# A change to a kernel

A Trainium2 kernel in raw Bass. Each change is traced through the code before it is run; then its result is given, and at the end why.

## The inputs

From the reference program:

~~~python
kernel_name = 'mk_gnn_preln_d2_gnn_r8_18cc71'
~~~

The reference program's inputs, by name, type and shape:

~~~text
x: float32 [6250, 64]
src: int32 [206250]
dst: int32 [206250]
edge_attr_128: float32 [206250, 128]
edge_attr_64: float32 [206250, 64]
L0_gnn_W1: float32 [128, 64]
L0_gnn_b1: float32 [64]
L0_gnn_W2: float32 [64, 64]
L0_gnn_b2: float32 [64]
L0_gnn_W3: float32 [64, 64]
L0_gnn_b3: float32 [64]
L1_gnn_W_lin: float32 [128, 128]
L1_gnn_b_lin: float32 [128]
L1_gnn_W_out: float32 [64, 128]
L1_gnn_b_out: float32 [64]
~~~

## The kernel

This version passes the check below. Parts that the changes do not touch are left out, as marked.

~~~python
import concourse.bass as bass
from concourse import mybir
from contextlib import ExitStack
P = 128
NODES, EDGES = 6250, 206250
C = 64
RBF = 128
K = 26
CHUNKS = 62
T = K * CHUNKS
EDGES_PAD = P * T
NB = 49
# ... lines 13 to 16 left out
ROW = 496
# ... lines 18 to 25 left out
END_SECTIONS = [(0, 8), (8, 16), (16, 24), (24, 32), (32, 40), (40, 44), (44, 48), (48, NB)]
QUADS = [(b, min(b + 4, NB)) for b in range(0, NB, 4)]
# ... lines 28 to 33 stand in the diff
BANK = 512
assert EDGES <= EDGES_PAD and NODES < NODES_PAD and RP * RC * ROW == EDGES_PAD
assert 2 <= LAG < GROUPS
assert K2 * CHUNKS2 == T and CHUNKS2 % 2 == 0 and CB * (K2 + 1) == BANK
assert CHUNKS % 2 == 0 and ROW < BANK and TURNS * WB == NB and 2 * WB <= PAIR_G and TURNS + 1 < CHUNKS // 2 - 1
fp32 = mybir.dt.float32
bf16 = mybir.dt.bfloat16
i32 = mybir.dt.int32
ALU = mybir.AluOpType
ACT = mybir.ActivationFunctionType
AX = mybir.AxisListType
def section_of(b, sections=SECTIONS):
    return [b0 <= b < b1 for b0, b1 in sections].index(True)
class Chain:
    def __init__(self, eng, sem):
        self.eng, self.sem, self.n = eng, sem, 0
    def step(self, ins):
        self.n += 1
        ins.then_inc(self.sem, 1)
        return self.n
    def then_wait(self, ins):
        self.eng.wait_ge(self.sem, self.step(ins))
# ... lines 56 to 63 left out
def over_channels(ap, n=C):
    return ap.unsqueeze(1).to_broadcast([ap.shape[0], n, ap.shape[1]])
def over_last(ap, n=C):
    return ap.unsqueeze(2).to_broadcast([ap.shape[0], ap.shape[1], n])
def flat(ap):
    return ap.rearrange("p c t -> p (c t)")
# ... lines 70 to 80 left out
def setup_phase(nc, d, s, m):
    with ExitStack() as ctx:
        sb = lambda name, shape, dt=fp32: ctx.enter_context(nc.sbuf_tensor(name, shape, dt))
# ... lines 84 to 88 left out
        def _(sp):
            x_rows = d.x.rearrange("(p b) c -> p b c", b=NB)
            for n, (b0, b1) in enumerate(SETUP_SECTIONS):
# ... lines 92 to 99 left out
            for n, (b0, b1) in enumerate(SETUP_SECTIONS):
# ... lines 101 to 104 left out
        def _(pool):
            nc.gpsimd.iota(m.node_i[:, :], [[1, NB]], base=0, channel_multiplier=NB).then_inc(s.iota_ready, 1)
# ... lines 107 to 112 stand in the diff
            act.dma_start(m.sources[:, :], d.src_rows).then_inc(s.sources_in, 16)
            act.dma_start(m.w2_raw[:, :], d.W2).then_inc(s.w_in, 16)
            act.dma_start(m.b1_raw[:, :], d.b1.rearrange("(c o) -> c o", o=1)).then_inc(s.w_in, 16)
            act.dma_start(m.b23_f[:, 0:C], d.b2.unsqueeze(0).to_broadcast([3, C])).then_inc(s.w_in, 16)
            act.dma_start(m.b23_f[:, C:2 * C], d.b3.unsqueeze(0).to_broadcast([3, C])).then_inc(s.w_in, 16)
# ... lines 118 to 122 left out
            for n, (b0, b1) in enumerate(SETUP_SECTIONS):
# ... lines 124 to 128 left out
        def _(dve):
# ... lines 130 to 132 left out
            def centre(n):
# ... lines 134 to 136 left out
                ch.then_wait(nc.vector.tensor_reduce(mean, m.x[:, b0:b1, :], AX.X, ALU.add))
                ch.then_wait(nc.vector.tensor_scalar(mean, mean, 1.0 / C, None, ALU.mult))
                nc.vector.tensor_tensor(xc[:, b0:b1, :], m.x[:, b0:b1, :], over_last(mean), ALU.subtract).then_inc(s.xc1_ready, 1)
            def spread(n):
                b0, b1 = SETUP_SECTIONS[n]
                var = stat[:, NB + b0:NB + b1]
                dve.wait_ge(s.sq1_ready, n + 1)
                ch.then_wait(nc.vector.tensor_reduce(var, sq[:, b0:b1, :], AX.X, ALU.add))
                nc.vector.tensor_scalar(var, var, 1.0 / C, EPS, ALU.mult, ALU.add).then_inc(s.var1_ready, 1)
# ... lines 146 to 150 left out
            spread(0)
            centre(2)
            finish(0)
            spread(1)
            finish(1)
            spread(2)
# ... lines 157 to 163 stand in the diff
    dve.wait_ge(s.dst_in, 16)
    ch.then_wait(nc.vector.tensor_copy(m.early.dst_f[:, :], m.early.dst_i[:, :]))
    ch.then_wait(nc.vector.tensor_tensor(m.same[:, :], m.early.dst_f[:, 1:T + 1], m.early.dst_f[:, 0:T], ALU.is_equal))
    ch.step(nc.vector.tensor_copy(m.d0[:, :], m.early.dst_f[:, 1:2]))
    ch.step(nc.vector.tensor_copy(m.d0_i[:, :], m.early.dst_i[:, 1:2]))
    ch.then_wait(nc.vector.tensor_tensor(m.link[:, :], m.early.dst_f[:, 1:2], m.early.dst_f[:, T:T + 1], ALU.is_equal))
    ch.then_wait(nc.vector.tensor_tensor(m.link[:, :], m.link[:, :], m.same[:, 0:1], ALU.mult))
    dve.wait_ge(s.w_in, 80)
    ch.step(nc.vector.tensor_scalar(m.w1h[:, :], m.w1_raw[:, :], 0.5, None, ALU.mult))
    ch.step(nc.vector.tensor_scalar(m.b1h[:, :], m.b1_raw[:, :], 0.5, None, ALU.mult))
    dve.wait_ge(s.w3_in, 16)
    ch.step(nc.vector.tensor_scalar(m.w23[0:C, 0:C], m.w2_raw[:, :], 2.0, None, ALU.mult))
    ch.then_wait(nc.vector.tensor_copy(m.b23_hi[:, :], m.b23_f[:, :]))
    ch.then_wait(nc.vector.tensor_tensor(m.b23_r[:, :], m.b23_f[:, :], m.b23_hi[:, :], ALU.subtract))
    ch.then_wait(nc.vector.tensor_copy(m.b23_mid[:, :], m.b23_r[:, :]))
    ch.then_wait(nc.vector.tensor_tensor(m.b23_r[:, :], m.b23_r[:, :], m.b23_mid[:, :], ALU.subtract))
    ch.then_wait(nc.vector.tensor_copy(m.b23_lo[:, :], m.b23_r[:, :]))
    ch.then_wait(nc.vector.tensor_scalar(m.b23_s[:, :], m.b23_hi[:, :], m.ident[0:3, 0:1], None, ALU.mult))
    for part, r in ((m.b23_mid, 1), (m.b23_lo, 2)):
        ch.then_wait(nc.vector.scalar_tensor_tensor(m.b23_s[:, :], part[:, :], m.ident[0:3, r:r + 1], m.b23_s[:, :],
# ... lines 184 to 187 left out
    nc.vector.tensor_scalar(m.first[:, :], m.early.dst_f[:, 1:T + 1], m.d0[:, 0:1], None, ALU.is_equal).then_inc(s.prepared, 1)
    ends = m.early.ends[:, :]
    ch.then_wait(nc.vector.tensor_tensor(ends, m.early.dst_f[:, T + 1:T + 2], m.d0[:, :], ALU.not_equal))
    ch.then_wait(nc.vector.tensor_tensor(ends, ends, m.same[:, 0:1], ALU.mult))
    ch.then_wait(nc.vector.scalar_tensor_tensor(m.carried[:, :], m.d0[:, :], 1.0, ends, ALU.add, ALU.mult))
    ch.then_wait(nc.vector.tensor_scalar(m.carried[:, :], m.carried[:, :], -1.0, None, ALU.add))
def search_table(nc, dve, s, m):
    ch = Chain(dve, s.table_dve)
# ... lines 196 to 206 left out
def sum_phase(nc, d, s, m):
    with ExitStack() as ctx:
        sb = lambda name, shape, dt=fp32: ctx.enter_context(nc.sbuf_tensor(name, shape, dt))
        pb = lambda name, shape: ctx.enter_context(nc.psum_tensor(name, shape, fp32))
# ... lines 211 to 214 left out
        rows = sb("rows1", [P, K, C])
        g = [sb(f"h_src{q}", [P, K, C]) for q in range(2)]
        idx = [sb(f"idx1_{q}", [P, K], i32) for q in range(2)]
        mask = [sb(f"mask1_{q}", [P, C, K + 1]) for q in range(2)]
        msg = sb("msg", [P, C, K + 1])
        run = sb("run", [P, C, K + 1])
# ... lines 221 to 230 left out
        tail_ps, link_ps = turned[:, 0:P], turned[:, P:2 * P]
        carry_ps = pb("carry_ps", [P, BANK])[:, 0:C]
# ... lines 233 to 240 left out
        def _(sp):
# ... lines 242 to 255 left out
            def store(k):
                sp.wait_ge(s.rows1_ready, k + 1)
                sp.dma_start(s1_rows[:, bass.ds(k * K, K), :], rows[:, :, :]).then_inc(s.rows1_stored, 16)
# ... lines 259 to 300 left out
        def _(pe):
# ... lines 302 to 309 left out
            def messages(i, j, first):
# ... lines 311 to 318 left out
                for t in range(n):
                    col = (j % GROUPS) * GC + t * P
                    nc.tensor.matmul(out[:, t, :], spef[q][:, col:col + P], m.w23[:, :], start=(t == 0), stop=False,
                                     skip_group_check=True)
                nc.tensor.matmul(out[:, 0:n, :].rearrange("p t c -> p (t c)"), m.bias_ones[:, :], m.bias_rows[:, 0:n * 2 * C],
                                 start=False, stop=True, skip_group_check=True).then_inc(s.hw_ready, 1)
            def search(w, b, first):
# ... lines 326 to 329 left out
                for c in range(RC):
                    for part in (m.early.table_hi, m.early.table_lo):
                        last = nc.tensor.matmul(found[b % 2][:, 0:ROW + 1], below[:, c, b * P:(b + 1) * P], part[:, c, :],
                                                start=(c == 0 and part is m.early.table_hi), stop=(c == RC - 1 and part is m.early.table_lo))
                last.then_inc(s.found_ready[b % 2], 1)
            def pair(i, first, searching=False, first_turn=False):
                for j in range(PAIR_G):
                    hidden(i, j, first)
                    if j >= LAG - 1:
                        messages(i, j - LAG + 1, first)
                    elif not first:
                        messages(i - 1, j - LAG + 1 + PAIR_G, False)
                    if searching and j % 2 == 0:
                        search(i - 1, j // 2, first_turn)
# ... lines 344 to 359 left out
        def _(act):
# ... lines 361 to 367 left out
            def spread_mask(k, q, first):
                if not first:
                    act.wait_ge(s.scan1_ready, k - 1)
                nc.scalar.copy(mask[q][:, :, 1:], over_channels(m.same[:, bass.ds(k * K, K)])).then_inc(s.mask1_ready, 1)
            def to_rows(k, first):
                act.wait_ge(s.scan1_ready, k + 1)
                if not first:
                    act.wait_ge(s.rows1_stored, 16 * k)
                nc.scalar.copy(rows[:, :, :], run[:, :, 1:].rearrange("p c t -> p t c")).then_inc(s.rows1_ready, 1)
            def pair(i, first, last):
                for j in range(PAIR_G):
                    softplus(i, j)
                    q = j // GROUPS
                    if j % GROUPS == LAG - 1 and not (first and q == 0):
                        to_rows(i * 2 + q - 1, first)
                    if j == LAG:
                        spread_mask(i * 2 + 1, 1, first)
                    if j == GROUPS + LAG and not last:
                        spread_mask(i * 2 + 2, 0, False)
# ... lines 387 to 403 left out
        def _(dve):
# ... lines 405 to 478 left out
            def pair(i, first, searching=False, first_turn=False, last=False):
                for j in range(PAIR_G):
                    if searching and j == 0:
                        below_nodes(i - 1, first_turn)
                    clamp(i, j)
                    if searching and j % 2 == 0 and 0 < j // 2 <= WB:
                        count_edges(i - 1, j // 2 - 1)
                    if j >= 1:
                        softplus_max(i, j - 1, first)
                    elif not first:
                        softplus_max(i - 1, PAIR_G - 1, False)
                    if j >= LAG:
                        message(i, j - LAG, first, last and j - LAG >= GROUPS)
                    elif not first:
                        message(i - 1, j - LAG + PAIR_G, False)
                if searching:
                    for b in range((PAIR_G + 1) // 2 - 1, WB):
                        count_edges(i - 1, b)
# ... lines 497 to 518 left out
def node_phase(nc, d, s, m):
    with ExitStack() as ctx:
        sb = lambda name, shape, dt=fp32: ctx.enter_context(nc.sbuf_tensor(name, shape, dt))
        pb = lambda name, shape: ctx.enter_context(nc.psum_tensor(name, shape, fp32))
# ... lines 523 to 564 left out
        def _(act):
            def output_half(u):
                c0, c1 = QUADS[u]
                act.wait_ge(s.ho_ready, u + 1)
                for b in range(c0, c1):
                    last = nc.scalar.activation(ho[:, b, :], car[u % 2][:, (b - c0) * C:(b - c0 + 1) * C], ACT.Copy, scale=m.has[:, b:b + 1])
# ... lines 571 to 590 left out
        def _(pe):
            pe.wait_ge(s.wab_in, 64)
            def turn_quad(u):
# ... lines 594 to 597 left out
                for b in range(b0, b1):
                    last = nc.tensor.transpose(turn[u % 2][:, (b - b0) * P:(b - b0 + 1) * P], h2[:, b, :], m.ident[:, :])
                last.then_inc(s.turned2, 1)
            def product(u):
# ... lines 602 to 608 left out
                for b in range(b0, b1):
                    at = (b - b0) * P
                    last = nc.tensor.matmul(ab[u % 2][:, at:at + P], h2t[u % 2][:, at:at + P], wab[:, :], start=True, stop=True)
                last.then_inc(s.ab_ready, 1)
                for b in range(b0, b1):
                    at = b - b0
                    last = nc.tensor.matmul(car[u % 2][:, at * C:(at + 1) * C], h2t[u % 2][0:C, at * P:(at + 1) * P], wo2[:, :],
                                            start=True, stop=True)
                last.then_inc(s.ho_ready, 1)
            def carried(u):
# ... lines 619 to 622 left out
                for b in range(b0, b1):
                    last = nc.tensor.matmul(ring[u % 4][:, (b - b0) * (C + 1):(b - b0 + 1) * (C + 1)], ends[:, b, :], m.carry1[:, :],
# ... lines 625 to 635 left out
        def _(dve):
# ... lines 637 to 640 left out
            def normalise(n):
                b0, b1 = SECTIONS[n]
                part = slice(b0, b1)
# ... lines 644 to 661 left out
            dve.sem_inc(s.ends_ready, 1)
            for u, (b0, b1) in enumerate(QUADS):
                dve.wait_ge(s.car1_ready, u + 1)
                quad = ring[u % 4][:, 0:(b1 - b0) * (C + 1)].rearrange("p (b c) -> p b c", c=C + 1)
                ch.step(nc.vector.tensor_tensor(m.x[:, b0:b1, :], m.x[:, b0:b1, :], quad[:, :, 0:C], ALU.add))
                ch.step(nc.vector.tensor_scalar(m.keep[:, b0:b1], quad[:, :, C], -1.0, 1.0, ALU.mult, ALU.add))
                dve.wait_ge(s.node_dve, ch.n)
                dve.sem_inc(s.car1_used, 1)
            normalise(0)
            for n, (b0, b1) in enumerate(SECTIONS):
# ... lines 672 to 678 left out
            ch.step(nc.vector.tensor_tensor(m.keep2[:, :], m.keep[:, :], m.has[:, :], ALU.mult))
            dve.wait_ge(s.node_dve, ch.n)
def softmax_phase(nc, d, s, m):
    with ExitStack() as ctx:
# ... lines 683 to 707 stand in the diff
        mm, e_car = sb("mm", [P, C]), sb("e_car", [P, C])
        carry = sb("carry2", [P, 3, C])
# ... lines 710 to 725 stand in the diff
            load_b(1)
# ... lines 727 to 786 stand in the diff
            exp_of(w_old[:, :], 1)
            exp_of(w_new[:, :], 2)
            exp_of(m.fix[:, 0, :], 3)
            exp_of(e_car[:, :], 4)
# ... lines 791 to 882 stand in the diff
            ch.then_wait(nc.vector.tensor_tensor_scan(open_t[:, 0, 1:], tl[:, 3, :], tl[:, 0, :], 0.0, ALU.mult, ALU.max))
            ch.then_wait(nc.vector.tensor_tensor(w_old[:, :], open_t[:, 0, 0:P], open_t[:, 0, 1:], ALU.subtract))
            nc.vector.tensor_scalar(w_old[:, :], w_old[:, :], 0.0, None, ALU.min).then_inc(s.exp_asked, 1)
            nc.vector.tensor_tensor(w_new[:, :], tl[:, 0, :], open_t[:, 0, 1:], ALU.subtract).then_inc(s.exp_asked, 1)
            dve.wait_ge(s.exp_answered, 2)
            ch.then_wait(nc.vector.tensor_tensor(w_old[:, :], w_old[:, :], tl[:, 3, :], ALU.mult))
            for r in (1, 2):
                ch.then_wait(nc.vector.tensor_tensor(tl[:, r, :], tl[:, r, :], w_new[:, :], ALU.mult))
                ins = nc.vector.tensor_tensor_scan(open_t[:, r, 1:], w_old[:, :], tl[:, r, :], 0.0, ALU.mult, ALU.add)
                if r == 1:
                    ch.then_wait(ins)
                else:
# ... lines 895 to 900 stand in the diff
            dve.wait_ge(s.exp_answered, 4)
            nc.vector.tensor_tensor(m.fix[:, 1:3, :], carry[:, 1:3, :], e_car[:, :].unsqueeze(1).to_broadcast([P, 2, C]),
                                    ALU.mult).then_inc(s.fix_ready, 1)
        @block.tensor
        def _(pe):
            pe.wait_ge(s.open_row_in, 16)
            nc.tensor.transpose(open_ps[0:C, 0:P], open_row[:, C:2 * C], m.ident[:, :]).then_inc(s.open_turned, 1)
# ... lines 908 to 929 stand in the diff
            nc.tensor.transpose(tail_ps[:, 3, :], m.link[:, 0:1].to_broadcast([P, C]), m.ident[:, :]).then_inc(s.tail2_turned, 1)
            pe.wait_ge(s.open2_ready, 1)
            for r in range(3):
                last = nc.tensor.transpose(carry_ps[:, r, :], open_t[:, r, 0:P], m.ident[0:C, 0:C])
            last.then_inc(s.carry2_turned, 1)
def end_phase(nc, d, s, m):
    with ExitStack() as ctx:
        sb = lambda name, shape, dt=fp32: ctx.enter_context(nc.sbuf_tensor(name, shape, dt))
        pb = lambda name, shape: ctx.enter_context(nc.psum_tensor(name, shape, fp32))
# ... lines 939 to 944 left out
        nft = [sb(f"nft{q}", [C, BANK]) for q in range(2)]
        turn = [pb(f"turn3_{q}", [P, BANK]) for q in range(2)]
        prod = [pb(f"prod{q}", [P, BANK]) for q in range(2)]
        car = [pb(f"car2_{q}", [P, BANK]) for q in range(4)]
# ... lines 949 to 964 left out
        def _(pe):
# ... lines 966 to 968 left out
            def carried(u):
# ... lines 970 to 972 left out
                for b in range(b0, b1):
                    last = nc.tensor.matmul(car[u % 4][:, (b - b0) * C:(b - b0 + 1) * C], ends[:, b, :], m.fix[:, 0, :], start=True, stop=True)
# ... lines 975 to 977 left out
                for b in range(b0, b1):
                    last = nc.tensor.matmul(turn[u % 2][:, (b - b0) * 2 * C:(b - b0 + 1) * 2 * C], ends[:, b, :],
                                            m.fix[:, 1:3, :].rearrange("p r c -> p (r c)"), start=True, stop=True)
                last.then_inc(s.addend_ready, 1)
            def turn_quad(u):
# ... lines 983 to 988 left out
                for b in range(b0, b1):
                    last = nc.tensor.transpose(turn[u % 2][0:C, (b - b0) * P:(b - b0 + 1) * P], nf[:, b, :], m.ident[:, :])
                last.then_inc(s.turned3, 1)
            def product(u):
# ... lines 993 to 996 left out
                for b in range(b0, b1):
                    last = nc.tensor.matmul(prod[u % 2][:, (b - b0) * C:(b - b0 + 1) * C],
# ... lines 999 to 1028 left out
        def _(dve):
# ... lines 1030 to 1042 left out
            def divide(n):
                b0, b1 = END_SECTIONS[n]
                own = agg[:, b0:b1, :]
# ... lines 1046 to 1051 left out
            def results(n):
                for u in quads_of(n, END_SECTIONS):
                    b0, b1 = QUADS[u]
                    dve.wait_ge(s.prod_ready, u + 1)
                    nc.vector.tensor_tensor(res[:, b0:b1, :], prod[u % 2][:, 0:(b1 - b0) * C].rearrange("p (b c) -> p b c", c=C),
                                            m.x[:, b0:b1, :], ALU.add).then_inc(s.res_ready, 1)
# ... lines 1058 to 1066 left out
class Semaphores:
    def __init__(self, sem):
# ... lines 1069 to 1077 left out
        self.b_open_ready = sem("b_open_ready")
        self.open_row_in = sem("open_row_in")
# ... lines 1080 to 1088 stand in the diff
        self.factor_ready = sem("factor_ready")
        self.factor_out = sem("factor_out")
# ... lines 1091 to 1140 left out
        self.vct_ready = sem("vct_ready")
        self.v_in = sem("v_in")
        self.mx_ready = sem("mx_ready")
        self.rows2_ready = sem("rows2_ready")
        self.rows2_stored = sem("rows2_stored")
        self.q_ready = sem("q_ready")
        self.w_ready = sem("w_ready")
        self.mask2_ready = sem("mask2_ready")
        self.b_ready = sem("b_ready")
        self.arg_ready = sem("arg_ready")
        self.step_ready = sem("step_ready")
        self.pw_ready = sem("pw_ready")
        self.wt_ready = sem("wt_ready")
        self.sums_ready = sem("sums_ready")
        self.den_copied = sem("den_copied")
        self.num_copied = sem("num_copied")
        self.mask2_zero = sem("mask2_zero")
# ... lines 1158 to 1164 stand in the diff
        self.bo_in = sem("bo_in")
        self.res_ready = sem("res_ready")
# ... lines 1167 to 1180 left out
        self.iota_ready = sem("iota_ready")
# ... lines 1182 to 1184 left out
        self.step_raw = sem("step_raw")
        self.zeros_ready = sem("zeros_ready")
# ... lines 1187 to 1193 stand in the diff
        self.agg2_in = [sem(f"agg2_in{n}") for n in range(len(END_SECTIONS))]
        self.x_in = [sem(f"x_in{n}") for n in range(len(SETUP_SECTIONS))]
        self.agg_in = [sem(f"agg_in{n}") for n in range(len(SECTIONS))]
class Dram:
    def __init__(self, nc, x, src, dst_ext, dst_rows, rbf_t, ef_t, W1, b1, W2, b2, W3, b3, wlin_t, b_lin, wout_t, b_out, out):
# ... lines 1199 to 1215 left out
        self.h1_tab = nc.dram_tensor("h1_tab", [NODES_PAD, C], fp32).ap()
        self.cnt_tab = nc.dram_tensor("cnt_tab", [NODES_PAD + 1, 1], fp32).ap()
# ... lines 1218 to 1223 stand in the diff
        self.x = sb("x_sb", [P, NB, C])
        self.node_i = sb("node_i", [P, NB], i32)
        self.same = sb("same", [P, T])
        self.ident = sb("ident", [P, P])
        self.ident_i = sb("ident_i", [P, P], i32)
# ... lines 1229 to 1233 left out
        self.last_i = sb("last_i", [P, NB], i32)
        self.start_i = sb("start_i", [P, NB], i32)
        self.d0 = sb("d0", [P, 1])
        self.d0_i = sb("d0_i", [P, 1], i32)
        self.turn_node = sb("turn_node", [P, WB, P])
        self.first = sb("first", [P, T])
        self.carried = sb("carried", [P, 1])
        self.carry1 = sb("carry1", [P, C + 1])
# ... lines 1242 to 1247 stand in the diff
        self.link = sb("link", [P, 1])
        self.tail2 = sb("tail2", [P, 3, C])
# ... lines 1250 to 1263 left out
class Early:
    def __init__(self, sb):
        self.dst_i = sb("dst_i", [P, T + 2], i32)
# ... lines 1267 to 1280 left out
        sb = lambda name, shape, dt=fp32: ctx.enter_context(nc.sbuf_tensor(name, shape, dt))
# ... lines 1282 to 1295 left out
    def padded(a, rows, fill=0):
# ... lines 1297 to 1301 left out
    before = np.concatenate([np.full((1,), -1, dst_pad.dtype), dst_pad[:-1]])
    after = np.concatenate([dst_pad[1:], np.full((1,), -1, dst_pad.dtype)])
# ... lines 1304 to 1322 left out
~~~

## The check

Each version is built for the chip and then run in the instruction-level simulator with its race detector on. The run must end, and the outputs must be finite and agree with the reference within bounds. A version can fail by a data race, a semaphore race, a deadlock, NaN or inf, wrong values, a read of memory that it has not written, or a refusal by the build. The simulator fills memory that was never written with NaN and refuses most reads of bytes that still belong to an earlier tile. The race detector takes semaphore waits and drains, with what follows from them, as order. Queue order serves between TensorE's matmuls and transposes, except in the row-tile case below; on another engine it does not order a compute instruction's write after an earlier compute instruction's read, whatever the distance. It also counts as data races, when nothing orders them, two engines on one PSUM bank and 32-partition quadrant, reads included; two matmuls from different row tiles of one tiling mode into one bank and quadrant; and two Pool instructions in which different Q7 cores both read or both write the same 16 partitions, the cores being counted from each operand's start partition. A wait on an engine's compute instruction covers its earlier compute instructions. Most reads of SBUF or PSUM bytes last written under another tensor's name are refused, padding included.

## Change 1, to the kernel above

~~~diff
--- before.py
+++ after.py
@@ -28,6 +28,7 @@
 SKIP = EDGES_PAD + 1
 K2 = 31
 CHUNKS2 = T // K2
+G2 = 3
 BLOCKS = 4
 CB = C // BLOCKS
 EPS = 1e-5
@@ -107,6 +108,9 @@
             nc.gpsimd.iota(m.ident_i[:, :], [[1, P]], base=0, channel_multiplier=-1).then_inc(s.iota_ready, 1)
             nc.gpsimd.iota(m.early.turn_i[:, :, :], [[1, WB], [NB, P]], base=0, channel_multiplier=0).then_inc(s.iota_ready, 1)
             nc.gpsimd.iota(m.early.table_row_i[:, :], [[1, RC]], base=0, channel_multiplier=RC).then_inc(s.iota_ready, 1)
+            nc.gpsimd.iota(m.chunk_end_i[:, :], [[K2, CHUNKS2 - 1]], base=K2, channel_multiplier=0).then_inc(s.iota_ready, 1)
+            nc.gpsimd.iota(m.column_i[:, :], [[1, K2 + 1]], base=0, channel_multiplier=0).then_inc(s.iota_ready, 1)
+            nc.gpsimd.iota(m.max_base_i[:, :], [[1, 1]], base=0, channel_multiplier=CHUNKS2).then_inc(s.iota_ready, 1)
         @block.scalar
         def _(act):
             act.dma_start(m.w1_raw[:, :], d.W1).then_inc(s.w_in, 16)
@@ -157,7 +161,7 @@
             finish(2)
 def prepare(nc, dve, s, m):
     ch = Chain(dve, s.prepare_dve)
-    dve.wait_ge(s.iota_ready, 4)
+    dve.wait_ge(s.iota_ready, 7)
     ch.step(nc.vector.tensor_copy(m.node[:, :], m.node_i[:, :]))
     ch.step(nc.vector.tensor_scalar(m.ident[:, :], m.ident_i[:, :], 0.0, None, ALU.is_equal))
     ch.step(nc.vector.memset(m.bias_ones[:, :], 1.0))
@@ -683,25 +687,34 @@
         sb = lambda name, shape, dt=fp32: ctx.enter_context(nc.sbuf_tensor(name, shape, dt))
         pb = lambda name, shape: ctx.enter_context(nc.psum_tensor(name, shape, fp32))
         K1 = K2 + 1
-        g = [sb(f"ah_src{q}", [P, K2, 2 * C]) for q in range(2)]
+        g = [sb(f"ah_src{r}", [P, K2, 2 * C]) for r in range(G2)]
         vin = sb("vin", [P, K2, C])
         rows = sb("rows2", [P, K2, 2 * C])
         unit = lambda name: sb(name, [P, C, K1])
-        mask = [unit(f"mask2_{q}") for q in range(2)]
         b_run = [unit(f"b_run{q}") for q in range(2)]
-        mx, pw, qs, den, num = unit("mx"), unit("pw"), unit("qs"), unit("den"), unit("num")
-        fm, fm_max = sb("fm", [P, C, K2]), sb("fm_max", [P, C])
-        zb_ps = pb("zb_ps", [P, C * K1])
-        wt_ps = pb("wt_ps", [P, C * K1])
-        zb = zb_ps[:, :].rearrange("p (c t) -> p c t", t=K1)
-        wt = wt_ps[:, :].rearrange("p (c t) -> p c t", t=K1)
-        blocks = [slice(n * CB, (n + 1) * CB) for n in range(BLOCKS)]
+        mx = [unit(f"mx{q}") for q in range(2)]
+        den = [unit(f"den{q}") for q in range(2)]
+        num = [unit(f"num{q}") for q in range(2)]
+        wt = [sb(f"wt{r}", [P, CB, K1]) for r in range(2)]
+        mask = [sb(f"mask2_{q}", [P, CB, K1]) for q in range(2)]
+        bank = lambda name: pb(name, [P, BANK])[:, :].rearrange("p (c t) -> p c t", t=K1)
+        mask_ps = [bank(f"mask_ps{q}") for q in range(2)]
+        zb = [bank(f"zb_ps{r}") for r in range(2)]
+        pw = [bank(f"pw_ps{r}") for r in range(2)]
+        qs = bank("qs_ps")
+        open_ps = pb("open_ps", [P, BANK])
+        parts = [slice(n * CB, (n + 1) * CB) for n in range(BLOCKS)]
+        first_row = g[(CHUNKS2 - 2) % G2][:, 0:K1 // 2, :].rearrange("p t c -> p (t c)")
+        picked = b_run[1]
+        ends_at = sb("ends_at", [P, CHUNKS2 - 1])
+        first_n, first_chunk, first_col = sb("first_n", [P, 1]), sb("first_chunk", [P, 1]), sb("first_col", [P, 1])
+        first_one = sb("first_one", [P, K1])
+        first_i = sb("first_i", [P, 1], i32)
         open_row = sb("open_row", [P, 2 * C])
         open_h2t = sb("open_h2t", [C + 1, P])
         wb = sb("wb", [C + 1, C])
-        open_ps = wt_ps[:, 0:BANK]
-        tail_ps = zb_ps[0:C, 0:BANK].rearrange("p (r n) -> p r n", n=P)
-        carry_ps = zb_ps[:, BANK:BANK + 3 * C].rearrange("p (r c) -> p r c", c=C)
+        tail_ps = flat(zb[0])[0:C, :].rearrange("p (r n) -> p r n", n=P)
+        carry_ps = flat(zb[1])[:, 0:3 * C].rearrange("p (r c) -> p r c", c=C)
         tl = sb("tl", [C, 4, P])
         open_t = sb("open2_t", [C, 3, P + 1])
         w_old, w_new = sb("w_old", [C, P]), sb("w_new", [C, P])
@@ -710,16 +723,19 @@
         block = ctx.enter_context(nc.Block())
         s2_rows = d.s2.rearrange("(p t) c -> p t c", t=T)
         v_rows = d.v.rearrange("(p t) c -> p t c", t=T)
-        LASTP = CHUNKS2 // 2 - 1
+        max_rows = d.maxima.rearrange("(p k) n -> p k n", k=CHUNKS2)
         @block.sync
         def _(sp):
             def load_b(k):
                 if k:
                     sp.wait_ge(s.vct_ready, k)
                 sp.dma_start(vin[:, :, :], v_rows[:, k * K2:(k + 1) * K2, :]).then_inc(s.v_in, 16)
-            def store(k):
+            def store_sums(k):
                 sp.wait_ge(s.rows2_ready, k + 1)
                 sp.dma_start(s2_rows[:, k * K2:(k + 1) * K2, :], rows[:, :, :]).then_inc(s.rows2_stored, 16)
+            def store_max(k):
+                sp.wait_ge(s.mx_ready, BLOCKS * (k + 1))
+                sp.dma_start(max_rows[:, k, :], flat(mx[k % 2])).then_inc(s.mx_stored[k % 2], 16)
             sp.dma_start(wb[0:C, :], d.wlin_t[C:2 * C, 0:C]).then_inc(s.wb_in, 16)
             sp.dma_start(wb[C:C + 1, :], d.b_lin[0:C].unsqueeze(0)).then_inc(s.wb_in, 16)
             load_b(0)
@@ -727,60 +743,85 @@
             for k in range(CHUNKS2):
                 if k + 2 < CHUNKS2:
                     load_b(k + 2)
-                store(k)
+                if k:
+                    store_sums(k - 1)
+                store_max(k)
+            store_sums(CHUNKS2 - 1)
             sp.wait_ge(s.rows2_stored, 16 * CHUNKS2)
+            for q in range(2):
+                sp.wait_ge(s.mx_stored[q], 16 * CHUNKS2 // 2)
         @block.gpsimd
         def _(pool):
             nc.gpsimd.indirect_dma_start(open_row[:, :], None, d.tab2,
                                          bass.IndirectOffsetOnAxis(m.d0_i[:, 0:1], 0)).then_inc(s.open_row_in, 16)
             pool.wait_ge(s.sources_in, 16)
             for k in range(CHUNKS2):
-                if k >= 2:
-                    pool.wait_ge(s.q_ready, BLOCKS * (k - 1))
+                if k >= G2:
+                    pool.wait_ge(s.q_ready, BLOCKS * (k - G2 + 1))
                 for t in range(K2):
-                    nc.gpsimd.indirect_dma_start(g[k % 2][:, t, :], None, d.tab2,
-                                                 bass.IndirectOffsetOnAxis(m.sources[:, k * K2 + t:k * K2 + t + 1], 0)).then_inc(s.gather2_in[k % 2], 16)
+                    nc.gpsimd.indirect_dma_start(g[k % G2][:, t, :], None, d.tab2,
+                                                 bass.IndirectOffsetOnAxis(m.sources[:, k * K2 + t:k * K2 + t + 1], 0)).then_inc(s.gather2_in[k % G2], 16)
+            pool.wait_ge(s.first_found, 1)
+            pool.wait_ge(s.q_ready, BLOCKS * (CHUNKS2 - 1))
+            for q in range(2):
+                pool.wait_ge(s.mx_stored[q], 16 * CHUNKS2 // 2)
+            nc.gpsimd.indirect_dma_start(first_row, None, d.maxima,
+                                         bass.IndirectOffsetOnAxis(first_i[:, 0:1], 0)).then_inc(s.first_row_in, 16)
         @block.scalar
         def _(act):
-            def spread(k, q, first):
-                if not first:
-                    act.wait_ge(s.mx_ready, k - 1)
-                nc.scalar.copy(mask[q][:, :, 1:], over_channels(m.same[:, bass.ds(k * K2, K2)])).then_inc(s.mask2_ready, 1)
+            def spread_mask(k):
+                if k >= 2:
+                    act.wait_ge(s.w_ready, BLOCKS * (k - 1))
+                same = over_channels(m.same[:, k * K2:(k + 1) * K2], CB)
+                nc.scalar.copy(mask_ps[k % 2][:, :, 1:], same).then_inc(s.mask2_ready, 1)
+                nc.scalar.copy(mask[k % 2][:, :, 1:], same).then_inc(s.mask2_ready, 1)
+            def turn_b(k):
                 act.wait_ge(s.v_in, 16 * (k + 1))
-                if not first:
-                    act.wait_ge(s.z2_ready, k - 1)
+                if k >= 2:
+                    act.wait_ge(s.z2_ready, BLOCKS * (k - 1))
                     act.wait_ge(s.b_carry, k)
-                nc.scalar.copy(b_run[q][:, :, 1:], vin[:, :, :].rearrange("p t c -> p c t")).then_inc(s.vct_ready, 1)
-            def weights(k):
-                act.wait_ge(s.step_raw, k + 1)
-                nc.scalar.activation(wt[:, :, 1:], wt[:, :, 1:], ACT.Relu).then_inc(s.step_ready, 1)
-                act.wait_ge(s.arg_ready, k + 1)
-                nc.scalar.activation(pw[:, :, 1:], pw[:, :, 1:], ACT.Exp).then_inc(s.pw_ready, 1)
-                act.wait_ge(s.step_ready, k + 1)
-                nc.scalar.activation(wt[:, :, 1:], wt[:, :, 1:], ACT.Exp, scale=-1.0).then_inc(s.wt_ready, 1)
-            def to_rows(k, first):
-                act.wait_ge(s.sums_ready, 2 * (k + 1))
-                if not first:
+                nc.scalar.copy(b_run[k % 2][:, :, 1:], vin[:, :, :].rearrange("p t c -> p c t")).then_inc(s.vct_ready, 1)
+            def weights(k, b):
+                n, step, share = k * BLOCKS + b, wt[b % 2], pw[b % 2]
+                act.wait_ge(s.step_raw, n + 1)
+                nc.scalar.activation(step[:, :, 1:], step[:, :, 1:], ACT.Relu).then_inc(s.step_ready, 1)
+                act.wait_ge(s.arg_ready, n + 1)
+                nc.scalar.activation(share[:, :, 1:], share[:, :, 1:], ACT.Exp).then_inc(s.pw_ready, 1)
+                if k:
+                    act.wait_ge(s.sums_ready, 2 * (n - BLOCKS + 1))
+                nc.scalar.copy(share[:, :, 0:1], den[1 - k % 2][:, parts[b], K2:K1]).then_inc(s.d_carry, 1)
+                act.wait_ge(s.step_ready, n + 1)
+                nc.scalar.activation(step[:, :, 1:], step[:, :, 1:], ACT.Exp, scale=-1.0).then_inc(s.wt_ready, 1)
+            def sums_to_rows(k, part, cols, copied):
+                act.wait_ge(s.sums_ready, 2 * BLOCKS * (k + 1))
+                if k:
                     act.wait_ge(s.rows2_stored, 16 * k)
-                nc.scalar.copy(rows[:, :, 0:C], den[:, :, 1:].rearrange("p c t -> p t c")).then_inc(s.den_copied, 1)
-                nc.scalar.copy(rows[:, :, C:2 * C], num[:, :, 1:].rearrange("p c t -> p t c")).then_inc(s.num_copied, 1)
+                nc.scalar.copy(rows[:, :, cols], part[k % 2][:, :, 1:].rearrange("p c t -> p t c")).then_inc(copied, 1)
+            def num_to_rows(k):
+                sums_to_rows(k, num, slice(C, 2 * C), s.num_copied)
                 act.wait_ge(s.den_copied, k + 1)
                 act.wait_ge(s.num_copied, k + 1)
                 act.sem_inc(s.rows2_ready, 1)
-            def pair(i, first, last):
-                for q in range(2):
-                    k = i * 2 + q
-                    weights(k)
-                    if not last:
-                        spread(k + 2, q, False)
-                    to_rows(k, first and q == 0)
-            act.wait_ge(s.mask2_zero, 2)
-            spread(0, 0, True)
-            spread(1, 1, True)
-            pair(0, True, False)
-            with act.Fori(1, LASTP) as i:
-                pair(i, False, False)
-            pair(LASTP, False, True)
+            act.wait_ge(s.mask2_zero, 4)
+            act.wait_ge(s.carries_zero, 1)
+            spread_mask(0)
+            turn_b(0)
+            turn_b(1)
+            for k in range(CHUNKS2):
+                if k + 1 < CHUNKS2:
+                    spread_mask(k + 1)
+                weights(k, 0)
+                if k:
+                    sums_to_rows(k - 1, den, slice(0, C), s.den_copied)
+                weights(k, 1)
+                if k:
+                    num_to_rows(k - 1)
+                weights(k, 2)
+                weights(k, 3)
+                if k + 2 < CHUNKS2:
+                    turn_b(k + 2)
+            sums_to_rows(CHUNKS2 - 1, den, slice(0, C), s.den_copied)
+            num_to_rows(CHUNKS2 - 1)
             def exp_of(ap, n):
                 act.wait_ge(s.exp_asked, n)
                 nc.scalar.activation(ap, ap, ACT.Exp).then_inc(s.exp_answered, 1)
@@ -791,92 +832,84 @@
         @block.vector
         def _(dve):
             ch = Chain(dve, s.soft_dve)
-            nc.vector.memset(mask[0][:, :, 0:1], 0.0).then_inc(s.mask2_zero, 1)
-            nc.vector.memset(mask[1][:, :, 0:1], 0.0).then_inc(s.mask2_zero, 1)
-            ch.step(nc.vector.memset(mx[:, :, K2:K1], 0.0))
-            ch.step(nc.vector.memset(m.seg_m[:, :], 0.0))
-            ch.step(nc.vector.memset(den[:, :, K2:K1], 0.0))
-            ch.step(nc.vector.memset(num[:, :, K2:K1], 0.0))
+            for q in range(2):
+                nc.vector.memset(mask_ps[q][:, :, 0:1], 0.0).then_inc(s.mask2_zero, 1)
+                nc.vector.memset(mask[q][:, :, 0:1], 0.0).then_inc(s.mask2_zero, 1)
+                ch.step(nc.vector.memset(wt[q][:, :, 0:1], 0.0))
+            for part in (mx, den, num):
+                ch.step(nc.vector.memset(part[1][:, :, K2:K1], 0.0))
             ch.step(nc.vector.memset(open_h2t[C:C + 1, :], 1.0))
-            dve.wait_ge(s.bo_in, 16)
-            ch.step(nc.vector.tensor_tensor(m.x[:, :, :], m.x[:, :, :], m.bo[:, :].unsqueeze(1).to_broadcast([P, NB, C]), ALU.add))
+            dve.wait_ge(s.soft_dve, ch.n)
+            dve.sem_inc(s.carries_zero, 1)
             dve.wait_ge(s.open_turned, 1)
             ch.step(nc.vector.tensor_copy(open_h2t[0:C, :], open_ps[0:C, 0:P]))
             dve.wait_ge(s.soft_dve, ch.n)
             dve.sem_inc(s.open_h2t_ready, 1)
+            dve.wait_ge(s.bo_in, 16)
+            ch.step(nc.vector.tensor_tensor(m.x[:, :, :], m.x[:, :, :], m.bo[:, :].unsqueeze(1).to_broadcast([P, NB, C]), ALU.add))
             dve.wait_ge(s.b_open_ready, 1)
             nc.vector.tensor_copy(b_run[0][:, :, 0:1], open_ps[:, P:P + C].unsqueeze(2)).then_inc(s.b_carry, 1)
-            dve.wait_ge(s.b_carry, 1)
-            ch.then_wait(nc.vector.memset(wt[:, :, 0:1], 0.0))
-            def spread_b(k, q, first):
+            ch.then_wait(nc.vector.tensor_reduce(first_n[:, :], m.first[:, :], AX.X, ALU.add))
+            ch.then_wait(nc.vector.tensor_scalar(ends_at[:, :], m.chunk_end_i[:, :], first_n[:, 0:1], None, ALU.is_lt))
+            ch.then_wait(nc.vector.tensor_reduce(first_chunk[:, :], ends_at[:, :], AX.X, ALU.add))
+            ch.step(nc.vector.tensor_tensor(first_i[:, :], first_chunk[:, :], m.max_base_i[:, :], ALU.add))
+            ch.then_wait(nc.vector.scalar_tensor_tensor(first_col[:, :], first_chunk[:, :], -float(K2), first_n[:, :], ALU.mult, ALU.add))
+            ch.step(nc.vector.tensor_scalar(first_one[:, :], m.column_i[:, :], first_col[:, 0:1], None, ALU.is_equal))
+            dve.wait_ge(s.soft_dve, ch.n)
+            dve.sem_inc(s.first_found, 1)
+            def carry_b(k):
                 dve.wait_ge(s.vct_ready, k + 1)
-                dve.wait_ge(s.mask2_ready, k + 1)
-                if not first:
-                    nc.vector.tensor_copy(b_run[q][:, :, 0:1], b_run[1 - q][:, :, K2:K1]).then_inc(s.b_carry, 1)
-                    dve.wait_ge(s.b_carry, k + 1)
-                for part in blocks:
-                    nc.vector.tensor_tensor_scan(flat(b_run[q][:, part, :]), flat(mask[q][:, part, :]), flat(b_run[q][:, part, :]), 0.0,
-                                                 ALU.mult, ALU.add).then_inc(s.b_ready, 1)
-            def attention(k, q):
-                dve.wait_ge(s.z2_ready, k + 1)
-                nc.vector.tensor_copy(zb[:, :, 0:1], mx[:, :, K2:K1]).then_inc(s.m_carry, 1)
-                dve.wait_ge(s.m_carry, k + 1)
-                nc.vector.tensor_tensor_scan(flat(mx[:, :, :]), flat(mask[q][:, :, :]), zb_ps[:, :], 0.0,
-                                             ALU.mult, ALU.max).then_inc(s.mx_ready, 1)
-                dve.wait_ge(s.mx_ready, k + 1)
-                nc.vector.tensor_tensor(wt[:, :, 1:], zb[:, :, 1:], mx[:, :, 0:K2], ALU.subtract).then_inc(s.step_raw, 1)
-                nc.vector.scalar_tensor_tensor(pw[:, :, 1:], zb[:, :, 1:], 0.0, mx[:, :, 1:], ALU.max, ALU.subtract).then_inc(s.arg_ready, 1)
-            def first_max(k):
-                for part in (slice(0, C // 2), slice(C // 2, C)):
-                    nc.vector.tensor_tensor(fm[:, part, :], mx[:, part, 1:], over_channels(m.first[:, bass.ds(k * K2, K2)], C // 2),
-                                            ALU.mult).then_inc(s.first_masked, 1)
-                dve.wait_ge(s.first_masked, 2 * (k + 1))
-                nc.vector.tensor_reduce(fm_max[:, :], fm[:, :, :], AX.X, ALU.max).then_inc(s.first_reduced, 1)
-                dve.wait_ge(s.first_reduced, k + 1)
-                nc.vector.tensor_tensor(m.seg_m[:, :], m.seg_m[:, :], fm_max[:, :], ALU.max).then_inc(s.first_kept, 1)
-                dve.wait_ge(s.first_kept, k + 1)
-            def weighted(k, q):
-                dve.wait_ge(s.pw_ready, k + 1)
-                for part in blocks:
-                    nc.vector.tensor_tensor(qs[:, part, 1:], pw[:, part, 1:],
-                                            g[q][:, :, C + part.start:C + part.stop].rearrange("p t c -> p c t"), ALU.mult).then_inc(s.q_ready, 1)
-                nc.vector.tensor_copy(pw[:, :, 0:1], den[:, :, K2:K1]).then_inc(s.d_carry, 1)
-                nc.vector.tensor_copy(qs[:, :, 0:1], num[:, :, K2:K1]).then_inc(s.n_carry, 1)
-            def scale_step(k):
-                dve.wait_ge(s.wt_ready, k + 1)
-                nc.vector.tensor_tensor(wt[:, :, 1:], wt[:, :, 1:], over_channels(m.same[:, bass.ds(k * K2, K2)]), ALU.mult).then_inc(s.w_ready, 1)
-            def sums(k, first):
-                dve.wait_ge(s.d_carry, k + 1)
-                dve.wait_ge(s.w_ready, k + 1)
-                if not first:
-                    dve.wait_ge(s.rows2_ready, k)
-                nc.vector.tensor_tensor_scan(flat(den[:, :, :]), wt_ps[:, :], flat(pw[:, :, :]), 0.0,
-                                             ALU.mult, ALU.add).then_inc(s.sums_ready, 1)
-                dve.wait_ge(s.q_ready, BLOCKS * (k + 1))
-                dve.wait_ge(s.n_carry, k + 1)
-                nc.vector.tensor_tensor_scan(flat(num[:, :, :]), wt_ps[:, :], flat(qs[:, :, :]), 0.0,
-                                             ALU.mult, ALU.add).then_inc(s.sums_ready, 1)
-                dve.wait_ge(s.sums_ready, 2 * (k + 1))
-            def pair(i, first, last):
-                for q in range(2):
-                    k = i * 2 + q
-                    attention(k, q)
-                    if not (last and q == 1):
-                        spread_b(k + 1, 1 - q, False)
-                        first_max(k)
-                    weighted(k, q)
-                    scale_step(k)
-                    sums(k, first and q == 0)
-            spread_b(0, 0, True)
-            pair(0, True, False)
-            with dve.Fori(1, LASTP) as i:
-                pair(i, False, False)
-            pair(LASTP, False, True)
-            for r, part in enumerate((mx, den, num)):
+                dve.wait_ge(s.b_ready, BLOCKS * k)
+                nc.vector.tensor_copy(b_run[k % 2][:, :, 0:1], b_run[1 - k % 2][:, :, K2:K1]).then_inc(s.b_carry, 1)
+            def fill_b(k, b):
+                dve.wait_ge(s.vct_ready, k + 1)
+                dve.wait_ge(s.mask2_ready, 2 * (k + 1))
+                dve.wait_ge(s.b_carry, k + 1)
+                run = flat(b_run[k % 2][:, parts[b], :])
+                nc.vector.tensor_tensor_scan(run, flat(mask_ps[k % 2]), run, 0.0, ALU.mult, ALU.add).then_inc(s.b_ready, 1)
+            def attention(k, b):
+                n, own, logit = k * BLOCKS + b, mx[k % 2][:, parts[b], :], zb[b % 2]
+                dve.wait_ge(s.z2_ready, n + 1)
+                if k >= 2 and b == 0:
+                    dve.wait_ge(s.mx_stored[k % 2], 16 * (k // 2))
+                nc.vector.tensor_tensor_scan(flat(own), flat(mask[k % 2]), flat(logit), 0.0, ALU.mult, ALU.max).then_inc(s.mx_ready, 1)
+                dve.wait_ge(s.mx_ready, n + 1)
+                nc.vector.tensor_tensor(wt[b % 2][:, :, 1:], logit[:, :, 1:], own[:, :, 0:K2], ALU.subtract).then_inc(s.step_raw, 1)
+                nc.vector.scalar_tensor_tensor(pw[b % 2][:, :, 1:], logit[:, :, 1:], 0.0, own[:, :, 1:], ALU.max, ALU.subtract).then_inc(s.arg_ready, 1)
+            def sums(k, b):
+                n, step, share, c = k * BLOCKS + b, wt[b % 2], pw[b % 2], parts[b]
+                dve.wait_ge(s.wt_ready, n + 1)
+                nc.vector.tensor_tensor(step[:, :, 1:], step[:, :, 1:], mask_ps[k % 2][:, :, 1:], ALU.mult).then_inc(s.w_ready, 1)
+                dve.wait_ge(s.pw_ready, n + 1)
+                dve.wait_ge(s.d_carry, n + 1)
+                nc.vector.tensor_tensor(qs[:, :, 1:], share[:, :, 1:],
+                                        g[k % G2][:, :, C + c.start:C + c.stop].rearrange("p t c -> p c t"), ALU.mult).then_inc(s.q_ready, 1)
+                nc.vector.tensor_copy(qs[:, :, 0:1], num[1 - k % 2][:, c, K2:K1]).then_inc(s.n_carry, 1)
+                dve.wait_ge(s.w_ready, n + 1)
+                if k >= 2:
+                    dve.wait_ge(s.rows2_ready, k - 1)
+                nc.vector.tensor_tensor_scan(flat(den[k % 2][:, c, :]), flat(step), flat(share), 0.0, ALU.mult, ALU.add).then_inc(s.sums_ready, 1)
+                dve.wait_ge(s.q_ready, n + 1)
+                dve.wait_ge(s.n_carry, n + 1)
+                nc.vector.tensor_tensor_scan(flat(num[k % 2][:, c, :]), flat(step), flat(qs), 0.0, ALU.mult, ALU.add).then_inc(s.sums_ready, 1)
+                dve.wait_ge(s.sums_ready, 2 * (n + 1))
+            for b in range(BLOCKS):
+                fill_b(0, b)
+            for k in range(CHUNKS2):
+                if k + 1 < CHUNKS2:
+                    carry_b(k + 1)
+                for b in range(BLOCKS):
+                    attention(k, b)
+                    if k + 1 < CHUNKS2:
+                        fill_b(k + 1, b)
+                    if b:
+                        sums(k, b - 1)
+                sums(k, BLOCKS - 1)
+            last = (CHUNKS2 - 1) % 2
+            for r, part in enumerate((mx[last], den[last], num[last])):
                 ch.step(nc.vector.tensor_copy(m.tail2[:, r, :], part[:, :, K2]))
             dve.wait_ge(s.soft_dve, ch.n)
             dve.sem_inc(s.tail2_ready, 1)
-            first_max(CHUNKS2 - 1)
             dve.wait_ge(s.tail2_turned, 1)
             ch.then_wait(nc.vector.tensor_copy(tl[:, :, :], tail_ps[:, :, :]))
             ch.then_wait(nc.vector.memset(open_t[:, :, :], 0.0))
@@ -895,6 +928,10 @@
                     ins.then_inc(s.open2_ready, 1)
             dve.wait_ge(s.carry2_turned, 1)
             ch.then_wait(nc.vector.tensor_copy(carry[:, :, :], carry_ps[:, :, :]))
+            dve.wait_ge(s.first_row_in, 16)
+            ch.then_wait(nc.vector.tensor_tensor(picked[:, :, :], first_row.rearrange("p (c t) -> p c t", t=K1),
+                                                 first_one[:, :].unsqueeze(1).to_broadcast([P, C, K1]), ALU.mult))
+            ch.then_wait(nc.vector.tensor_reduce(m.seg_m[:, :], picked[:, :, :], AX.X, ALU.max))
             ch.then_wait(nc.vector.tensor_tensor(mm[:, :], m.seg_m[:, :], carry[:, 0, :], ALU.max))
             nc.vector.tensor_tensor(m.fix[:, 0, :], m.seg_m[:, :], mm[:, :], ALU.subtract).then_inc(s.exp_asked, 1)
             nc.vector.tensor_tensor(e_car[:, :], carry[:, 0, :], mm[:, :], ALU.subtract).then_inc(s.exp_asked, 1)
@@ -908,22 +945,21 @@
             pe.wait_ge(s.wb_in, 32)
             pe.wait_ge(s.open_h2t_ready, 1)
             nc.tensor.matmul(open_ps[:, P:P + C], open_h2t[:, :], wb[:, :], start=True, stop=True).then_inc(s.b_open_ready, 1)
-            def logits(k, i, q, first):
-                pe.wait_ge(s.b_ready, BLOCKS * (k + 1))
-                pe.wait_ge(s.gather2_in[q], 16 * K2 * (i + 1))
-                if not first:
-                    pe.wait_ge(s.step_raw, k)
-                    pe.wait_ge(s.arg_ready, k)
-                for part in blocks:
-                    nc.tensor.matmul(zb[:, part, 1:], m.ident[:, :], b_run[q][:, part, 1:], start=True, stop=False)
-                    last = nc.tensor.matmul(zb[:, part, 1:], m.ident[:, :],
-                                            g[q][:, :, part].rearrange("p t c -> p c t"), start=False, stop=True)
-                last.then_inc(s.z2_ready, 1)
-            logits(0, 0, 0, True)
-            logits(1, 0, 1, False)
-            with pe.Fori(1, CHUNKS2 // 2) as i:
-                logits(i * 2, i, 0, False)
-                logits(i * 2 + 1, i, 1, False)
+            pe.wait_ge(s.carries_zero, 1)
+            def logits(k, b):
+                n, out, c = k * BLOCKS + b, zb[b % 2], parts[b]
+                pe.wait_ge(s.b_ready, n + 1)
+                if n >= 2:
+                    pe.wait_ge(s.step_raw, n - 1)
+                    pe.wait_ge(s.arg_ready, n - 1)
+                nc.tensor.matmul(out[:, :, 1:], m.ident[:, :], b_run[k % 2][:, c, 1:], start=True, stop=False, skip_group_check=True)
+                nc.tensor.matmul(out[:, :, 0:1], m.ident[:, :], mx[1 - k % 2][:, c, K2:K1], start=False, stop=False, skip_group_check=True)
+                pe.wait_ge(s.gather2_in[k % G2], 16 * K2 * (k // G2 + 1))
+                nc.tensor.matmul(out[:, :, 1:], m.ident[:, :], g[k % G2][:, :, c].rearrange("p t c -> p c t"),
+                                 start=False, stop=True, skip_group_check=True).then_inc(s.z2_ready, 1)
+            for k in range(CHUNKS2):
+                for b in range(BLOCKS):
+                    logits(k, b)
             pe.wait_ge(s.tail2_ready, 1)
             for r in range(3):
                 nc.tensor.transpose(tail_ps[:, r, :], m.tail2[:, r, :], m.ident[:, :])
@@ -1080,9 +1116,9 @@
         self.open_turned = sem("open_turned")
         self.open_h2t_ready = sem("open_h2t_ready")
         self.wb_in = sem("wb_in")
-        self.first_masked = sem("first_masked")
-        self.first_reduced = sem("first_reduced")
-        self.first_kept = sem("first_kept")
+        self.first_row_in = sem("first_row_in")
+        self.first_found = sem("first_found")
+        self.mx_stored = [sem(f"mx_stored{q}") for q in range(2)]
         self.ends2_ready = sem("ends2_ready")
         self.fix_ready = sem("fix_ready")
         self.tail2_ready = sem("tail2_ready")
@@ -1158,7 +1194,7 @@
         self.soft_dve = sem("soft_dve")
         self.b_carry = sem("b_carry")
         self.z2_ready = sem("z2_ready")
-        self.m_carry = sem("m_carry")
+        self.carries_zero = sem("carries_zero")
         self.d_carry = sem("d_carry")
         self.n_carry = sem("n_carry")
         self.wo_in = sem("wo_in")
@@ -1187,7 +1223,7 @@
         self.rbf_in = [sem(f"rbf_in{q}") for q in range(2)]
         self.ef_in = [sem(f"ef_in{q}") for q in range(2)]
         self.gather1_in = [sem(f"gather1_in{q}") for q in range(2)]
-        self.gather2_in = [sem(f"gather2_in{q}") for q in range(2)]
+        self.gather2_in = [sem(f"gather2_in{q}") for q in range(G2)]
         self.idx1_in = [sem(f"idx1_in{q}") for q in range(2)]
         self.found_ready = [sem(f"found_ready{q}") for q in range(2)]
         self.last_in = [sem(f"last_in{j}") for j in range(GROUPS)]
@@ -1218,6 +1254,7 @@
         self.s1 = nc.dram_tensor("s1", [EDGES_PAD, C], fp32).ap()
         self.v = nc.dram_tensor("v", [EDGES_PAD, C], fp32).ap()
         self.tab2 = nc.dram_tensor("tab2", [NODES_PAD, 2 * C], fp32).ap()
+        self.maxima = nc.dram_tensor("maxima", [P * CHUNKS2, C * (K2 + 1)], fp32).ap()
         self.s2 = nc.dram_tensor("s2", [EDGES_PAD, 2 * C], fp32).ap()
 class Resident:
     def __init__(self, sb):
@@ -1242,6 +1279,9 @@
         self.keep = sb("keep", [P, NB])
         self.keep2 = sb("keep2", [P, NB])
         self.seg_m = sb("seg_m", [P, C])
+        self.chunk_end_i = sb("chunk_end_i", [P, CHUNKS2 - 1], i32)
+        self.column_i = sb("column_i", [P, K2 + 1], i32)
+        self.max_base_i = sb("max_base_i", [P, 1], i32)
         self.sources = sb("sources", [P, T], i32)
         self.bo = sb("bo", [P, C])
         self.fix = sb("fix", [P, 3, C])
~~~

### Trace

1. The hunks in order.
 - G2 = 3 is added.
 - Three Pool iotas fill `chunk_end_i`, `column_i`, `max_base_i`; `prepare` waits `iota_ready` 7.
 - The softmax buffers become three `g`, two each of `mx`, `den`, `num`, block-sized `wt` and `mask`, and eight PSUM banks.
 - SP gains `store_max` into DRAM `maxima`.
 - Pool rotates three `g` slots, then gathers `first_row`.
 - ACT and DVE loops are unrolled and work per block.
 - The end picks `seg_m` from the gathered row.
 - PE `logits` works per block and carries column 0.
 - Semaphores and DRAM/resident tensors are added.

2. Shapes. T = 26·62 = 1612, K2 = 31, CHUNKS2 = 52, K1 = 32, CB = 16, and 16·32 = 512, one bank. PSUM takes mask_ps 2, zb 2, pw 2, qs 1, open_ps 1 = 8 banks, exactly the PSUM. `tail_ps` (4·128 = 512) and `carry_ps` (192) fit in zb[0] and zb[1].

3. SBUF growth. `g` +15872, `mask` −12288, five units to six +8192, `wt` +4096, `fm` and `fm_max` −8192, small ones about +700: near +8.4 KB. The phase's own tensors come to about 152.7 KB in decimal bytes against about 212,800; the residents are around 45 KB. Some residents are unprinted, but a distance of over 10 KB appears to remain. Semaphores grow by two.

4. iotas. There were four; three more make 7, each into its own tensor. Nothing reads them before `prepare` has waited.

5. Does column 0 of zb receive the carry? The first matmul writes `out[:, :, 1:]` with start=True; the Trainium skill's PSUM page says this clears the bits of the whole bank. The carry matmul, start=False, finds column 0 clear and overwrites. The third adds only to 1:. All 512 columns are written before the scan.

6. Is the carry source ready? For k=0 it is `mx[1]` column 31, memset, behind `carries_zero`. For k=1, b=0, PE waits `b_ready` 5, from `fill_b(1,0)`, issued after `attention(0,0)` had waited `mx_ready` 1. The same holds for the middle and k=51. Overwriting `mx[k%2]` in `attention(k,b)` follows `z2_ready`, which covers PE's read in k−1 and, through PE's waits on `step_raw` and `arg_ready`, DVE's own reads at k−2.

7. Can zb collide? PE at n waits both counters for n−1, meaning block n−2 is finished; DVE waits `z2_ready` n+1. The two use different banks otherwise.

8. pw bank. DVE writes it in attention; ACT waits `arg_ready` n+1, applies Exp, writes column 0 from `den`; DVE returns only after `pw_ready` and `d_carry` n+1. Reuse at n comes after `sums(n-2)`, which ends on `sums_ready`. wt is guarded likewise by `step_raw`, `step_ready`, `wt_ready`, and its column 0 is a memset zero. qs is touched by DVE alone, with `q_ready`, `n_carry` and `sums_ready` waits.

9. mask_ps bank. `spread_mask(k)` for k≥2 waits `w_ready` 4(k−1): every product of chunk k−2 is complete and covers earlier scans of `mask` and `mask_ps`. `fill_b` waits `mask2_ready` 2(k+1). ACT starts behind `mask2_zero` 4, so the column-0 memsets are ordered. DVE and ACT hold opposite parities.

10. den and num. `sums(k,b)`, k≥2, waits `rows2_ready` k−1, so chunk k−2 is copied. ACT's carry read of the same `den` slot in chunk k−1 is closed by `d_carry` in `sums(k-1,b)`. ACT reads `den[1-k%2]` after `sums_ready` 2(n−3), the previous chunk's block b.

11. b_run. `turn_b(2)` waits `z2_ready` 4 and `b_carry` 2: logits of chunk 0 and `carry_b(1)` are done. `carry_b(k)` waits `b_ready` 4k before reading column 31 of the other slot and overwriting column 0. `fill_b` waits `b_carry` k+1; `b_carry` 1 comes from the open row.

12. g slots. Pool k=3 waits `q_ready` 4, chunk 0 complete; k=51 waits 4·49 = 196. PE waits 496·(k//3+1). Later increments of the same slot need `q_ready` of this chunk, hence a passed PE wait. DVE's g read follows `z2_ready`, hence the gather.

13. mx stores. `attention(2,0)` waits `mx_stored[0]` 16; `store_max(2)` is issued after `mx_ready` 12, so the two stores never share the count in flight. The total is 16·26 = 416, and `16 * CHUNKS2 // 2` is 416.

14. Is there a wait cycle?
 - SP iteration k: `load_b(k+2)` needs `turn_b(k+1)`, made in ACT iteration k−1; `store_sums(k-1)` needs ACT iteration k after `weights(k,1)`; `store_max(k)` needs DVE k.
 - DVE `attention(k,0)` needs `store_max(k-2)`, SP iteration k−2.
 - DVE `carry_b(k+1)` needs `turn_b(k+1)`, which needs logits of k−1 and `carry_b(k)`, both past.
 - ACT `sums_to_rows(k-1)` needs `store_sums(k-2)`, SP iteration k−1. ACT `spread_mask(k+1)` needs `sums(k-1,3)`, the end of DVE k−1, which needs past weights.

 At k=0 `vct_ready` reaches 2 after `load_b(1)`. At k=51 no b work remains, and the trailing copies and `store_sums(51)` drain. No cycle forms.

15. Is `seg_m` the same value? With first_n = 31 the ends below it number 0, column 31; with 32, chunk 1, column 1; with 1612, chunk 51, column 31. The scan resets at segment starts and rises within the first segment, so its last element is the maximum with 0, as before. Column 0 and the rest are finite and multiply by 0. Row index p·52 + chunk matches `(p k) n`.

16. Is `first_row` safe? g[50%3 = 2] rows 0:16 give 16·128 = 2048 = 64·32. Chunk 51 uses g[0]. Pool waits `q_ready` 204, chunks 0 to 50, `first_found`, and both stores at 416. `picked` is b_run[1], last used by logits of chunk 51, whose `z2_ready` DVE has waited on; it is fully written before the reduce.

17. Operands. Each two-input DVE instruction has at most one PSUM tensor among its inputs: scans pair mask_ps with run, mask with zb, step with pw or qs. PSUM outputs are fp32; Pool never touches PSUM. Dependent small ops on `first_chunk`, `first_n`, `first_col` each follow a wait.

18. Weighing. The riskiest new access is the gather into `first_row` over g[2] from freshly stored `maxima`; `q_ready` 204 and the two waits on `mx_stored` at 416 close it. The next, the column-0 matmul, is closed by the `start=True` before it. Remaining doubt lies in unprinted residents and in builder checks. The forecast is a pass.

Verdict before the run: it passes the check (chance of passing: 84 in 100).

### Result

The version passed the check. It also gave the right result on a Trainium2 chip.

## Why change 1 passed

A near version failed with a data race:

~~~text
PsumBankConflict: PSUM bank conflict (core 0): DVE READ(pw_ps0) and the earlier Activation WRITE(pw_ps0) both use PSUM bank 4, partitions 0-31, and nothing orders them: the earlier instruction is Activation instruction #1089 and engine DVE is only synchronized with Activation instructions through #1088.
Prior Instruction I-9167 : ACT TensorCopy out=[dt.float32@pw_ps0_set:[[512, 128], [32, 16]]] in=[dt.float32@den1_set+31:[[2048, 128], [32, 16]]]  update:S[d_carry]++1
[cut]
~~~

From that version to this one:

~~~diff
--- before.py
+++ after.py
@@ -788,9 +788,9 @@
                 act.wait_ge(s.arg_ready, n + 1)
                 nc.scalar.activation(share[:, :, 1:], share[:, :, 1:], ACT.Exp).then_inc(s.pw_ready, 1)
-                act.wait_ge(s.step_ready, n + 1)
-                nc.scalar.activation(step[:, :, 1:], step[:, :, 1:], ACT.Exp, scale=-1.0).then_inc(s.wt_ready, 1)
                 if k:
                     act.wait_ge(s.sums_ready, 2 * (n - BLOCKS + 1))
                 nc.scalar.copy(share[:, :, 0:1], den[1 - k % 2][:, parts[b], K2:K1]).then_inc(s.d_carry, 1)
+                act.wait_ge(s.step_ready, n + 1)
+                nc.scalar.activation(step[:, :, 1:], step[:, :, 1:], ACT.Exp, scale=-1.0).then_inc(s.wt_ready, 1)
             def sums_to_rows(k, part, cols, copied):
                 act.wait_ge(s.sums_ready, 2 * BLOCKS * (k + 1))
@@ -882,8 +882,8 @@
                 nc.vector.tensor_tensor(step[:, :, 1:], step[:, :, 1:], mask_ps[k % 2][:, :, 1:], ALU.mult).then_inc(s.w_ready, 1)
                 dve.wait_ge(s.pw_ready, n + 1)
+                dve.wait_ge(s.d_carry, n + 1)
                 nc.vector.tensor_tensor(qs[:, :, 1:], share[:, :, 1:],
                                         g[k % G2][:, :, C + c.start:C + c.stop].rearrange("p t c -> p c t"), ALU.mult).then_inc(s.q_ready, 1)
                 nc.vector.tensor_copy(qs[:, :, 0:1], num[1 - k % 2][:, c, K2:K1]).then_inc(s.n_carry, 1)
-                dve.wait_ge(s.d_carry, n + 1)
                 dve.wait_ge(s.w_ready, n + 1)
                 if k >= 2:
~~~

The easiest place to break is the bank of `pw[b % 2]`. ACT writes column 0 with `nc.scalar.copy(share[:, :, 0:1], ...)` and DVE reads columns `1:` for the `qs` product. The columns are disjoint, but the bank and quadrants are the same. The Trainium skill's PSUM page says two engines on one bank and quadrant collide whatever the bytes, and the check counts this as a data race.

In the near version the copy came after the `wt` Exp. DVE's waits before the product, `wt_ready` and `pw_ready`, covered only instructions ahead of it, while `d_carry` was awaited after the product. The message names the ACT write from `den1_set+31` into `pw_ps0` with `S[d_carry]++1`, Activation #1089, with DVE synchronized only through #1088, likely the `wt` Exp. The DVE reader is not printed; it is likely the `qs` product.

Here `dve.wait_ge(s.d_carry, n + 1)` stands before the product. The copy also now precedes the `wt` Exp, so the wait on `wt_ready` covers it too. Whether either edit alone would suffice was not run; the moved wait is on the copy's own `d_carry`, and the moved copy is covered by the wait on `wt_ready`, by the check's rule that a wait on an engine's compute instruction covers its earlier compute instructions, so each orders this pair.

Reuse is closed as well: ACT touches the bank only after `arg_ready` n+1, and DVE reaches block n+2 only after `sums(k, b)` has ended on `sums_ready`.

The trace in hindsight. The forecast was right. Step 8 decided it: "DVE returns only after `pw_ready` and `d_carry`" is the order that the near version lacked, though step 18 ranked the gather into `first_row` as riskiest. Recounted: 8 PSUM banks, +8364 bytes of SBUF, `q_ready` 204, `mx_stored` 416 and 496 per slot turn all hold. Step 3's residents, "around 45 KB", rested on left-out lines; the build's acceptance settles the space, and the run settles the doubt over builder checks.

To carry over. When one engine fills a carry column of a PSUM tile while another reads its other columns, check that the reader's wait covers the carry write before its first access to that bank that is not already ordered ahead of the carry write, not merely before the instruction that uses the carry.
